# A change to a kernel

A Trainium2 kernel in raw Bass. Each change is traced through the code before it is run; then its result is given, and at the end why.

## The inputs

From the reference program:

~~~python
kernel_name = 'mk_hybrid_d1_jaxref_r4_875da4'
~~~

The reference program's inputs, by name, type and shape:

~~~text
L0_attn_a_x: float32 [16, 1024, 256]
L0_attn_a_W_in: float32 [256, 256]
L0_attn_a_b_in: float32 [256]
L0_attn_a_W_gx: float32 [256, 256]
L0_attn_a_b_gx: float32 [256]
L0_attn_a_W_ga: float32 [256, 256]
L0_attn_a_b_ga: float32 [256]
L0_attn_a_a_param: float32 [256]
L0_attn_a_W_out: float32 [256, 256]
L0_attn_a_b_out: float32 [256]
L0_attn_b_Wqkv: float32 [768, 256]
L0_attn_b_bqkv: float32 [768]
L0_attn_b_Wr: float32 [257, 16]
L0_attn_b_br: float32 [257]
L0_ffn_W_r: float32 [256, 256]
L0_ffn_W_k: float32 [256, 256]
L0_ffn_W_v: float32 [256, 256]
L0_ffn_mu_r: float32 [256]
L0_ffn_mu_k: float32 [256]
~~~

## The kernel

This version passes the check below. Parts that the changes do not touch are left out, as marked.

~~~python
from contextlib import ExitStack
import numpy as np
import concourse.bass as bass
from concourse import mybir
F32 = mybir.dt.float32
F16 = mybir.dt.float16
BF16 = mybir.dt.bfloat16
ALU = mybir.AluOpType
ACT = mybir.ActivationFunctionType
AX_X = mybir.AxisListType.X
P = 128
D = 256
NF = D // P
S = 1024
CH = 512
NC = S // CH
NT = CH // P
HEADS = 16
HD = D // HEADS
WIN = 128
R = 2 * WIN + 1
EPS = 1e-5
HP = 2
NPR = HEADS // HP
VW = 32
NTI = S // P
TW = 3 * P
WW = 2 * TW
TR = 4 * P
LO = TW
# ... lines 31 to 38 stand in the diff
R_FAR = R_ONE + 2
R_MAX = R_FAR + 4
ROW_MAX = 2 * HD
ROW_LO = ROW_MAX + 1
ROW_ONE = ROW_LO + HD
ROW_FAR = ROW_ONE + 2
ROWS = ROW_FAR + 4
def dram(t, offset, ap):
    return bass.AP(tensor=t.tensor, offset=offset, ap=ap)
class Pool:
    def __init__(self, nc, ctx):
        self.nc, self.ctx = nc, ctx
    def sb(self, name, shape, dt=F32):
        return self.ctx.enter_context(self.nc.sbuf_tensor(name, shape, dt))
    def ps(self, name, shape):
        return self.ctx.enter_context(self.nc.psum_tensor(name, shape, F32))
    def sems(self, names):
        return [self.ctx.enter_context(self.nc.semaphore(n)) for n in names.split()]
PRODUCTS_HI, PRODUCTS_LO = ((0, 0), (0, 1)), ((1, 0),)
def feature_major(pe, banks, w, x, ready, free, wait_hi, wait_lo):
    wait_hi()
    for products in (PRODUCTS_HI, PRODUCTS_LO):
        if products is PRODUCTS_LO:
            wait_lo()
        for o in range(NF):
            if products is PRODUCTS_HI:
                free(o)
            for f in range(NF):
                for px, pw in products:
                    mm = pe.matmul(banks[o][:], w[:, pw, f, o * P:(o + 1) * P], x[:, px, f, :],
                                   start=(px == 0 and pw == 0 and f == 0), stop=(px == 1 and f == NF - 1),
                                   skip_group_check=True)
            if products is PRODUCTS_LO:
                mm.then_inc(ready, 1)
def token_major(pe, banks, w, x, ready, free, wait_hi, wait_lo):
    wait_hi()
    for products in (PRODUCTS_HI, PRODUCTS_LO):
        if products is PRODUCTS_LO:
            wait_lo()
        for h in range(2):
            if products is PRODUCTS_HI:
                free(h)
            for t in (2 * h, 2 * h + 1):
                for f in range(NF):
                    for px, pw in products:
                        mm = pe.matmul(banks[h][:, (t % 2) * D:(t % 2 + 1) * D], x[:, px, f, t * P:(t + 1) * P],
                                       w[:, pw, f, :], start=(px == 0 and pw == 0 and f == 0 and t % 2 == 0),
                                       stop=(px == 1 and f == NF - 1), skip_group_check=True)
            if products is PRODUCTS_LO:
                mm.then_inc(ready, 1)
class Norm:
    def __init__(self, m, tag, low=False):
# ... lines 91 to 96 left out
        self.stats_done, self.rstd_done, self.norm_done, self.tr_ready, self.tr_copied = m.sems(" ".join(
            f"{tag}_{n}" for n in "stats_done rstd_done norm_done tr_ready tr_copied".split()))
        if low:
            self.tr_low, = m.sems(f"{tag}_tr_low")
    def dve_stats(self, dve, u, c, src):
        for t in range(NT):
            dve.bn_stats(self.stats[c][:, t, :], src[:, t, :]).then_inc(self.stats_done, 1)
# ... lines 104 to 107 left out
    def pool_rstd(self, pool, u, c, eps, minus_half):
        pool.wait_ge(self.stats_done, u * 2 * NT + 2 * NT)
        pool.tensor_tensor(self.ve[c][:], self.mv[c][:, :, 1], eps[:], ALU.add).then_inc(self.rstd_done, 1)
        pool.wait_ge(self.rstd_done, u * 2 + 1)
        pool.tensor_tensor(self.rstd[c][:], self.ve[c][:], minus_half[:], ALU.pow).then_inc(self.rstd_done, 1)
    def dve_apply(self, dve, u, c, src):
        dve.wait_ge(self.rstd_done, u * 2 + 2)
        for t in range(NT):
            dve.tensor_scalar(self.xn[c][:, t, :], src[:, t, :], self.mv[c][:, t, 0:1],
# ... lines 117 to 124 left out
    def act_copy(self, act, u, c, banks, dst):
        for f in range(NF):
            act.wait_ge(self.tr_ready, u * NF + f + 1)
            act.activation(dst[:, f, :], banks[f][:], ACT.Identity).then_inc(self.tr_copied, 1)
# ... lines 129 to 132 left out
class Ffn:
    def __init__(self, m, tag, tr_banks, banks, v_banks, w):
# ... lines 135 to 145 left out
        self.hi_done, self.lo_done, self.ka_hi, self.ka_lo = m.sems(
            f"{tag}_hi_done {tag}_lo_done {tag}_ka_hi {tag}_ka_lo")
        (self.zeroed, self.before_set, self.diff_done, self.mixed, self.r_ready, self.r_done, self.k_ready,
         self.k_done, self.ka_done, self.v_ready, self.rv_done, self.x_done) = m.sems(" ".join(
# ... lines 150 to 160 left out
    def dve_mix(self, dve, u, b, c):
# ... lines 162 to 167 left out
        for dst, mu in ((self.xk, self.w["mu_k"]), (self.xr, self.w["mu_r"])):
            if dst is self.xr:
                wait_pos(dve, self.lo_done, u * 2)
            for f in range(NF):
                dve.scalar_tensor_tensor(dst[:, f, :], self.diff[:, f, :], mu[:, f:f + 1],
                                         self.xt[c][:, f, 0:CH], ALU.mult, ALU.add).then_inc(self.mixed, 1)
    def act_high(self, act, u, n):
        src, dst = ((self.xk, self.xk2), (self.xr, self.xr2), (self.ka, self.ka2))[n]
# ... lines 176 to 179 left out
        act.activation(dst[:, 0], src[:], ACT.Identity).then_inc(self.ka_hi if n == 2 else self.hi_done, 1)
    def pool_low(self, pool, u, n):
        src, dst = ((self.xk, self.xk2), (self.xr, self.xr2), (self.ka, self.ka2))[n]
# ... lines 183 to 212 left out
    def dve_out(self, dve, u, x):
        for h in range(2):
            dve.wait_ge(self.r_done, u * 2 + h + 1)
            dve.wait_ge(self.v_ready, u * 2 + h + 1)
            dve.scalar_tensor_tensor(self.rv[:, 2 * h:2 * h + 2, :], self.tr[:, 2 * h:2 * h + 2, :], 1.0,
                                     self.v_banks[h][:].rearrange("p (t d) -> p t d", t=2),
                                     ALU.add, ALU.mult).then_inc(self.rv_done, 1)
        dve.wait_ge(self.rv_done, u * 2 + 2)
        dve.scalar_tensor_tensor(x[:], self.rv[:], 0.5, x[:], ALU.mult, ALU.add).then_inc(self.x_done, 1)
        dve.wait_ge(self.x_done, u + 1)
def split_weights(act, dve, w32, w16, copied, split, done, engine):
    for i, n in enumerate(w16):
# ... lines 225 to 228 left out
        else:
            dve.wait_ge(copied, i + 1)
            dve.tensor_tensor(w16[n][:, 1], w32[n][:], w16[n][:, 0], ALU.subtract).then_inc(split, 1)
def rows(w):
    return w.rearrange("(f p) n -> p f n", p=P)
def project(nc, a, scr, nb):
    with ExitStack() as ctx:
# ... lines 236 to 248 left out
        ident = m.sb("pj_ident", [P, P])
# ... lines 250 to 263 left out
        hh = [m.sb(f"pj_h{c}", [P, NF, CH]) for c in range(2)]
        lt = m.sb("pj_lt", [P, 2, NF, CH], F16)
        qh, ql, kh, kl = [m.sb(f"pj_{n}", [P, NF, CH], F16) for n in ("qh", "ql", "kh", "kl")]
# ... lines 267 to 271 left out
        x_loaded = m.sems("x_loaded0 x_loaded1")
        w_copied, w_split, xin_lo, h_hi, h_lo = m.sems("w_copied w_split xin_lo h_hi h_lo")
        x2_stored = m.sems("x2_stored0 x2_stored1")
# ... lines 275 to 294 left out
        def _(sp):
# ... lines 296 to 302 left out
            def body(u, b, c, on, nxt):
                if on[1]:
                    c1, b1 = 1 - c, b - (1 - c)
# ... lines 306 to 335 left out
        def _(pool):
# ... lines 337 to 346 left out
            def body(u, b, c, on, nxt):
                if isinstance(u, int) and u == 0:
                    ln1.pool_rstd(pool, 0, 0, eps, minus_half)
                if on[0]:
                    pool.wait_ge(x_loaded[c], b * 16 + 16)
                    if on[2]:
                        pool.wait_ge(x2_stored[c], b * 16)
                        pool.wait_ge(ln3.norm_done, (u - 1) * NT)
                    pool.tensor_tensor(xb[c][:], xl[c][:], b_out[:].unsqueeze(1).to_broadcast([P, NT, D]), ALU.add)\
                        .then_inc(bias_added, 1)
                if on[1]:
                    ffn.pool_low(pool, u - 1, 0)
                    ffn.pool_low(pool, u - 1, 1)
                    ffn.pool_square(pool, u - 1)
                if nxt >= 1:
                    ln1.pool_rstd(pool, u + 1, 1 - c, eps, minus_half)
                if on[1]:
                    ffn.pool_low(pool, u - 1, 2)
                if on[0]:
                    pool.wait_ge(h_hi, u + 1)
                    pool.tensor_tensor(h2[:, 1], hh[c][:], h2[:, 0], ALU.subtract).then_inc(h_lo, 1)
                if on[1]:
                    ln3.pool_rstd(pool, u - 1, 1 - c, eps, minus_half)
                if on[0]:
                    ffn.ln.pool_rstd(pool, u, c, eps, minus_half)
            rounds(pool, body)
        @block.scalar
        def _(act):
# ... lines 375 to 382 left out
            def body(u, b, c, on, nxt):
# ... lines 384 to 446 left out
        def _(dve):
# ... lines 448 to 451 left out
            dve.scalar_tensor_tensor(decay[:], v["a_param"][:], 0.0, sp_c[:], ALU.max, ALU.add).then_inc(sp_step, 1)
# ... lines 453 to 459 left out
            def split(u, hi, lo, hi_done, lo_done, bb, stored, bk):
                for o in range(NF):
                    dve.wait_ge(hi_done, u * NF + o + 1)
                    if o == 0:
                        wait_pos(dve, stored, u * 32)
                    dve.scalar_tensor_tensor(lo[:, o, :], bk[o][:], bb[:, o:o + 1], hi[:, o, :], ALU.add,
                                             ALU.subtract).then_inc(lo_done, 1)
            def body(u, b, c, on, nxt):
# ... lines 468 to 474 left out
                if on[0]:
                    dve.wait_ge(gx_done, u * NF + NF)
                    dve.scalar_tensor_tensor(tgx[:], tgx[:], 1.0, xin[:], ALU.add, ALU.mult).then_inc(xg_done, 1)
# ... lines 478 to 481 left out
                if on[0]:
# ... lines 483 to 485 left out
                    dve.tensor_scalar(zz[:], zz[:], 1.0, 0.0, ALU.add, ALU.max).then_inc(z_done, 1)
# ... lines 487 to 525 left out
                if on[0]:
                    for h in range(2):
                        dve.wait_ge(y_ready, u * 2 + h + 1)
                        dve.wait_ge(bias_added, u + 1)
                        dve.tensor_tensor(xb[c][:, 2 * h:2 * h + 2, :],
                                          bank[6 + h][:].rearrange("p (t d) -> p t d", t=2),
                                          xb[c][:, 2 * h:2 * h + 2, :], ALU.add).then_inc(x1_done, 1)
# ... lines 533 to 539 left out
            rounds(dve, body)
        @block.tensor
        def _(pe):
# ... lines 543 to 547 left out
            def body(u, b, c, on, nxt):
# ... lines 549 to 552 left out
                if on[2]:
                    ln3.pe_transpose(pe, u2, c, bank[0:2], ident,
# ... lines 555 to 559 left out
                if on[1]:
                    ffn.ln.pe_transpose(pe, u - 1, 1 - c, bank[4:6], ident,
# ... lines 562 to 579 left out
                if nxt >= 1:
                    ln1.pe_transpose(pe, u + 1, 1 - c, bank[2:4], ident,
                                     lambda f: pe.wait_ge(ga_done, u * NF + f + 1))
                if on[2]:
                    pe.wait_ge(ql_done, u2 * NF + NF)
                    for f in range(NF):
                        for qq in (qh, ql):
                            for ff in (far_h, far_l):
                                mm = pe.matmul(bank[0][0:32, :], ff[:, f, :], qq[:, f, :],
                                               start=(f == 0 and qq is qh and ff is far_h),
                                               stop=(f == NF - 1 and qq is ql and ff is far_l))
                    mm.then_inc(f_ready, 1)
# ... lines 592 to 594 left out
                    token_major(pe, bank[6:8], w["W_out"], h2, y_ready,
                                lambda h: pe.wait_ge(*((ffn.rv_done, (u - 1) * 2 + h + 1) if on[1] else
                                                       (gx_done, u * NF + h + 1))),
                                lambda: pe.wait_ge(h_hi, u + 1), lambda: pe.wait_ge(h_lo, u + 1))
            ln1.pe_transpose(pe, 0, 0, bank[2:4], ident, lambda f: None)
            rounds(pe, body)
def wait_pos(eng, sem, value):
# ... lines 602 to 619 stand in the diff
        tab = [m.sb(f"at_tab{i}", [P, HP, TW]) for i in range(TGS)]
        win = [m.sb(f"at_win{i}", [P, HP, TW]) for i in range(NTI)]
        pt = [m.sb(f"at_p{i}", [P, S]) for i in range(PTS)]
        os_ = m.sb("at_os", [P, CH])
# ... lines 624 to 630 stand in the diff
        w_lo = m.sb("at_w_lo", [P, TW], F16)
        wt = m.sb("at_wt", [P, TW], F16)
        sel = m.sb("at_sel", [P, 2])
        one = m.sb("at_one", [P, 1])
        zeros = m.sb("at_zeros", [P, P - 1])
# ... lines 636 to 666 stand in the diff
                sp.dma_start(sel[r + ROW_ONE:r + ROWS, :], a["sel"][0:R_MAX - R_ONE, :]).then_inc(c_loaded, 16)
                sp.dma_start(sel[r + ROW_MAX:r + ROW_LO, :], a["sel"][R_MAX - R_ONE:R_MAX - R_ONE + 1, :]).then_inc(c_loaded, 16)
                sp.dma_start(w32[r + ROW_ONE:r + ROW_FAR, :], a["br_pad"].unsqueeze(0).to_broadcast([2, TW])).then_inc(c_loaded, 16)
                sp.dma_start(w32[r:r + 2 * HD, :], dram(a["wr_pad"], 0, [[TW, HD], [0, 2], [1, TW]])).then_inc(c_loaded, 16)
                sp.dma_start(w32[r + ROW_LO:r + ROW_ONE, :], a["wr_pad"]).then_inc(c_loaded, 16)
            sp.dma_start(dram(scr["tab"], 0, [[TR, P], [P * TR, HP * NTI], [1, P - 1]]),
                         zeros[:].unsqueeze(1).to_broadcast([P, HP * NTI, P - 1])).then_inc(zeros_written, 16)
            sp.wait_ge(wt_split, 3)
# ... lines 675 to 681 stand in the diff
                    r = hh * HB
                    sp.dma_start(qs[slot][r:r + 2 * HD, :],
                                 dram(scr["q"], n * pair + hh * S, [[HP * S, HD], [part, 2], [1, S]])).then_inc(q_loaded[slot], 16)
                    sp.dma_start(qs[slot][r + ROW_LO:r + ROW_ONE, :],
                                 dram(scr["q"], n * pair + hh * S, [[HP * S, HD], [1, S]])).then_inc(q_loaded[slot], 16)
                    sp.dma_start(qs[slot][r + ROW_FAR:r + ROWS, :],
                                 dram(scr["far"], n * (HP * S) + hh * S, [[nb * HEADS * S, 4], [1, S]])).then_inc(q_loaded[slot], 16)
            def load_k(n, slot):
                for hh in range(HP):
                    r = hh * HB
                    for v in (LEFT, RIGHT):
                        sp.dma_start(ks[slot][r:r + 2 * HD, v, :],
                                     dram(scr["k"], n * pair + hh * S, [[HP * S, HD], [0, 2], [1, S]])).then_inc(k_loaded[slot], 16)
                    sp.dma_start(ks[slot][r + ROW_LO:r + ROW_ONE, :, :],
                                 dram(scr["k"], part + n * pair + hh * S, [[HP * S, HD], [0, 2], [1, S]])).then_inc(k_loaded[slot], 16)
            def load_v(n, slot):
                sp.dma_start(vs[slot][:].rearrange("p t w -> p (t w)"),
                             dram(scr["v"], n * (P * NTI * HP * VW), [[NTI * HP * VW, P], [1, NTI * HP * VW]]))\
                  .then_inc(v_loaded[slot], 16)
            def write_tables(n, c):
                sp.wait_ge(tab_taken, n * STEPS + HP * c + HP)
                wait_pos(sp, win_loaded[c % TGS], rounds_of(n, c) * 16)
                sp.dma_start(dram(scr["tab"], c * HP * P * TR + P - 1, [[TR, P], [P * TR, HP], [1, TW]]),
                             tab[c % TGS][:]).then_inc(tab_written[c % TGS], 16)
            def read_windows(n, c):
                if isinstance(n, int) and n == 0 and c == 0:
                    sp.wait_ge(zeros_written, 16)
                sp.wait_ge(tab_written[c % TGS], rounds_of(n, c) * 16 + 16)
                sp.dma_start(win[c][:],
                             dram(scr["tab"], c * HP * P * TR + P - 1, [[TR - 1, P], [P * TR, HP], [1, TW]]))\
                  .then_inc(win_loaded[c % TGS], 16)
            def store_att(n):
# ... lines 714 to 772 stand in the diff
                c = u // HP
                if u % HP == 0:
                    wait_pos(act, tab_lo, (p - 1) * STEPS + HP * c + HP)
                    wait_pos(act, tab_written[c % TGS], rounds_of(p, c) * 16)
# ... lines 777 to 797 stand in the diff
            dve.tensor_scalar(w32s[:], w32[:], w32[:, 0:1], None, ALU.subtract).then_inc(wt_split, 1)
            dve.wait_ge(wt_split, 1)
            dve.tensor_copy(w_hi[:], w32s[:]).then_inc(wt_split, 1)
            dve.wait_ge(wt_split, 2)
            dve.tensor_tensor(w_lo[:], w32s[:], w_hi[:], ALU.subtract).then_inc(wt_split, 1)
            dve.tensor_copy(ident_h[:], ident[:]).then_inc(ident_set, 1)
            for s in range(NSL):
                for hh in range(HP):
                    r0, r1 = hh * HB + 32, (hh + 1) * HB
# ... lines 807 to 820 stand in the diff
                dve.reciprocal(rden[:].unsqueeze(3), out[:, :, :, HD:HD + 1]).then_inc(rden_done, 1)
                dve.wait_ge(rden_done, n + 1)
# ... lines 823 to 973 stand in the diff
        bank = [m.ps(f"fi_bank{i}", [P, CH]) for i in range(8)]
        w_names = ["ffn_wr", "ffn_wk", "ffn_wv"]
        w32 = {n: m.sb(f"fi_{n}_32", [P, NF, D]) for n in w_names}
        w = {n: m.sb(f"fi_{n}", [P, 2, NF, D], F16) for n in w_names}
        v = {n: m.sb(f"fi_{n}", [P, NF]) for n in ("mu_r", "mu_k")}
        ident = m.sb("fi_ident", [P, P])
# ... lines 980 to 982 left out
        at = [m.sb(f"fi_at{c}", [P, NPR, NT, HP * HD]) for c in range(2)]
        xb = [m.sb(f"fi_xb{i}", [P, NT, D]) for i in range(4)]
        ffn = Ffn(m, "f2", bank[6:8], bank[0:4], bank[4:6], {"wr": w["ffn_wr"], "wk": w["ffn_wk"], "wv": w["ffn_wv"], **v})
        w_loaded, consts_set, x3_done = m.sems("f2_w_loaded f2_consts_set x3_done")
        w_copied, w_split = m.sems("f2_w_copied f2_w_split")
        x_loaded = m.sems("x2_loaded0 x2_loaded1")
        out_stored = m.sems(" ".join(f"out_stored{i}" for i in range(4)))
        loads = [(w32[n], rows(a[n])) for n in w_names] + [(v[n], a[n]) for n in v] + [(ident, a["ident"])]
        w_all = 16 * len(loads)
        nu = nb * NC
        def rounds(eng, body):
            def at(u):
                body(u, u // 2, u % 2, u % 4, lambda d: (u + d) // 4, nu - 1 - u)
            for u in range(nu):
                at(u)
        block = ctx.enter_context(nc.Block())
        @block.sync
        def _(sp):
            for dst, src in loads:
                sp.dma_start(dst[:], src).then_inc(w_loaded, 16)
            def load_x(b, c):
# ... lines 1004 to 1006 left out
                sp.dma_start(at[c][:].rearrange("p r t v -> p r (t v)"),
                             dram(scr["att"], b * (NPR * P * NTI * HP * HD) + c * (NT * HP * HD),
                                  [[NTI * HP * HD, P], [P * NTI * HP * HD, NPR], [1, NT * HP * HD]]))\
# ... lines 1010 to 1015 left out
            def body(u, b, c, s, gen, nxt):
                if nxt >= 4:
                    sp.wait_ge(x3_done, u + 3)
                    load_x(b + 2, c)
                sp.wait_ge(ffn.x_done, u + 1)
                sp.dma_start(a["out"][b, c * CH:(c + 1) * CH, :].rearrange("(t p) d -> p t d", p=P), xb[s][:])\
                  .then_inc(out_stored[s], 16)
            rounds(sp, body)
# ... lines 1024 to 1026 left out
        def _(pool):
# ... lines 1028 to 1034 left out
            def body(u, b, c, s, gen, nxt):
                ffn.pool_square(pool, u)
                if nxt >= 2:
                    ffn.ln.pool_rstd(pool, u + 2, c, eps, minus_half)
                ffn.pool_low(pool, u, 2)
                if nxt >= 1:
                    ffn.pool_low(pool, u + 1, 0)
                    ffn.pool_low(pool, u + 1, 1)
            rounds(pool, body)
        @block.scalar
        def _(act):
# ... lines 1046 to 1050 left out
            def body(u, b, c, s, gen, nxt):
                ffn.act_k(act, u)
                if nxt >= 1:
                    ffn.act_input(act, u + 1, 1 - c)
                ffn.act_high(act, u, 2)
                wait_pos(act, ffn.rv_done, u * 2)
                ffn.act_r(act, u)
                if nxt >= 1:
                    ffn.act_high(act, u + 1, 0)
                    ffn.act_high(act, u + 1, 1)
            rounds(act, body)
        @block.vector
        def _(dve):
# ... lines 1064 to 1066 left out
            def x3_of(u, b, c, s, gen):
                dve.wait_ge(x_loaded[c], b * 32 + 32)
                wait_pos(dve, out_stored[s], gen * 16)
                dve.tensor_tensor(xb[s][:].rearrange("p t (r v) -> p t r v", r=NPR),
                                  xl[c][:].rearrange("p t (r v) -> p t r v", r=NPR),
                                  at[c][:].rearrange("p r t v -> p t r v"), ALU.add).then_inc(x3_done, 1)
# ... lines 1073 to 1079 left out
            def body(u, b, c, s, gen, nxt):
                if nxt >= 2:
                    x3_of(u + 2, b + 1, c, (s + 2) % 4, gen(2))
                if nxt >= 1:
                    ffn.dve_mix(dve, u + 1, b + c, 1 - c)
                if nxt >= 2:
                    ffn.ln.dve_apply(dve, u + 2, c, xb[(s + 2) % 4])
                ffn.dve_out(dve, u, xb[s])
            rounds(dve, body)
        @block.tensor
        def _(pe):
# ... lines 1091 to 1093 left out
            def body(u, b, c, s, gen, nxt):
                def before(done):
                    return lambda i: wait_pos(pe, done, u * 2 - 1 + i) if not isinstance(u, int) or u > 0 else None
                ffn.pe_k(pe, u, before(ffn.k_done))
                if nxt >= 1:
                    ffn.ln.pe_transpose(pe, u + 1, 1 - c, bank[6:8], ident,
                                        lambda f: pe.wait_ge(ffn.ln.tr_copied, u * NF + f + 1))
                ffn.pe_r(pe, u, before(ffn.r_done))
                ffn.pe_v(pe, u, before(ffn.rv_done))
# ... lines 1103 to 1120 left out
def _layout(x, W_in, b_in, W_gx, b_gx, W_ga, b_ga, a_param, W_out, b_out, Wqkv, bqkv, Wr, br, W_r, W_k, W_v, mu_r, mu_k):
    w = Wqkv.reshape(HEADS, 3, HD, D)
    bb = bqkv.reshape(HEADS, 3, HD)
    at = np.clip(np.arange(TW), 0, R - 1)
# ... lines 1125 to 1134 left out
    pick = np.zeros((P, HP * (HD + 1)), np.float32)
    for hh in range(HP):
# ... lines 1137 to 1170 left out
~~~

## The check

Each version is built for the chip and then run in the instruction-level simulator with its race detector on. The run must end, and the outputs must be finite and agree with the reference within bounds. A version can fail by a data race, a semaphore race, a deadlock, NaN or inf, wrong values, a read of memory that it has not written, or a refusal by the build. The simulator fills memory that was never written with NaN and refuses most reads of bytes that still belong to an earlier tile.

## Change 1, to the kernel above

~~~diff
--- before.py
+++ after.py
@@ -31,8 +31,9 @@
 STEPS = NTI * HP
 HB = 64
 NSL = 3
-TLAG = 4
+NQ = 4
 MLEAD = 2
+HALF = S // 2
 PTS = 8
 TGS = 4
 R_ONE = 3 * HD
@@ -602,18 +603,17 @@
     if not isinstance(value, int) or value > 0:
         eng.wait_ge(sem, value)
 LEFT, RIGHT = range(2)
-def variants(i, j0, j1):
-    runs = ((LEFT, j0, min(j1, i + 2)), (RIGHT, max(j0, i + 2), j1))
-    return [(v, a, b) for v, a, b in runs if a < b]
+def alternate(x, n):
+    return [y for y in range(n, NTI, 2) if abs(y - x) <= 1]
 def attend(nc, a, scr, nb):
     npairs = nb * NPR
     with ExitStack() as ctx:
         m = Pool(nc, ctx)
         st = [m.ps(f"at_st{i}", [P, S]) for i in range(2)]
-        mx_bank = [m.ps(f"at_mx{i}", [P, CH]) for i in range(2)]
+        mx_bank = m.ps("at_mx", [P, HP * CH])
         tab_bank = m.ps("at_tab_bank", [P, CH])
         o_bank = m.ps("at_o", [P, CH])
-        qs = [m.sb(f"at_q{i}", [P, S], F16) for i in range(NSL)]
+        qs = [m.sb(f"at_q{i}", [P, S], F16) for i in range(NQ)]
         ks = [m.sb(f"at_k{i}", [P, 2, S], F16) for i in range(NSL)]
         vs = [m.sb(f"at_v{i}", [P, NTI, HP * VW]) for i in range(NSL)]
         pos = [m.sb(f"at_pos{i}", [P, NTI, HP, WW], F16) for i in range(NSL)]
@@ -624,7 +624,7 @@
         rden = m.sb("at_rden", [P, NTI, HP])
         att = m.sb("at_att", [P, NTI, HP * HD])
         mx = [m.sb(f"at_mx_sb{i}", [P, 2, HP * NT]) for i in range(2)]
-        mneg = [m.sb(f"at_mneg{i}", [P, HP * NT], F16) for i in range(2)]
+        mneg = [m.sb(f"at_mneg{i}", [P, NT, P], F16) for i in range(2)]
         w32 = m.sb("at_w32", [P, TW])
         w32s = m.sb("at_w32s", [P, TW])
         w_hi = m.sb("at_w_hi", [P, TW], F16)
@@ -636,31 +636,32 @@
         ident = m.sb("at_ident", [P, P])
         ident_h = m.sb("at_ident_h", [P, P], F16)
         (blank, one_set, c_loaded, zeros_written, rows_set, ident_set, wt_split, wt_loaded, tab_ready, tab_taken,
-         tab_hi, tab_lo, mx_done, mneg_done, mrow_ready, mrow_set, st_ready, exp_done, av_done, o_copied,
+         tab_hi, tab_lo, mx_ready, mx_done, mneg_done, mrow_ready, mrow_set, st_ready, exp_done, av_done, o_copied,
          out_ready, rden_done, att_done, att_stored) = m.sems(
              "blank one_set c_loaded zeros_written rows_set ident_set wt_split wt_loaded tab_ready tab_taken "
-             "tab_hi tab_lo mx_done mneg_done mrow_ready mrow_set st_ready exp_done av_done o_copied "
+             "tab_hi tab_lo mx_ready mx_done mneg_done mrow_ready mrow_set st_ready exp_done av_done o_copied "
              "out_ready rden_done att_done att_stored")
-        mx_ready = m.sems("mx_ready0 mx_ready1")
-        q_loaded, k_loaded, v_loaded = [m.sems(" ".join(f"{n}_loaded{i}" for i in range(NSL))) for n in "qkv"]
+        q_loaded = m.sems(" ".join(f"q_loaded{i}" for i in range(NQ)))
+        k_loaded, v_loaded = [m.sems(" ".join(f"{n}_loaded{i}" for i in range(NSL))) for n in "kv"]
         tab_written, win_loaded = [m.sems(" ".join(f"{n}{c}" for c in range(TGS))) for n in ("tab_written", "win_loaded")]
-        def table_of(n, s):
-            return (n + 2, s - TLAG) if s >= TLAG else (n + 1, STEPS - TLAG + s)
         TURNS = (STEPS // 2 - MLEAD, STEPS - MLEAD)
         def rounds_of(n, c):
             return n * (NTI // TGS) + c // TGS
         def max_of(n, s):
             return (n + 1, s + MLEAD) if s + MLEAD < STEPS else (n + 2, s + MLEAD - STEPS)
-        def turns(eng, body):
-            def at(n):
-                on = {d: 0 <= n + d < npairs for d in (-1, 0, 1, 2)}
-                body(n, n % NSL, lambda k: (n + k) // NSL, on)
+        def values_at(s):
+            if s < 2:
+                return [(-1, STEPS - 2 + s)]
+            if s < 5:
+                return []
+            return [(0, x) for x in range(2 * (s - 5), 2 * (s - 5) + 2)] if s < 8 else [(0, s - 2)]
+        def turns(body):
             for n in range(-2, npairs + 1):
-                at(n)
+                body(n, lambda d, n=n: 0 <= n + d < npairs)
         block = ctx.enter_context(nc.Block())
         @block.sync
         def _(sp):
-            sp.wait_ge(blank, 4)
+            sp.wait_ge(blank, 6)
             sp.dma_start(ident[:], a["ident"]).then_inc(c_loaded, 16)
             for hh in range(HP):
                 r = hh * HB
@@ -675,7 +676,7 @@
             for hh in range(HP):
                 for w, r0, r1 in ((w_hi, 0, ROW_MAX), (w_lo, ROW_LO, ROW_ONE), (w_hi, ROW_ONE, ROW_ONE + 1), (w_lo, ROW_ONE + 1, ROW_FAR)):
                     sp.dma_start(wt[hh * HB + r0:hh * HB + r1, :], w[hh * HB + r0:hh * HB + r1, :]).then_inc(wt_loaded, 16)
-            sp.wait_ge(rows_set, 6 * NSL)
+            sp.wait_ge(rows_set, 2 * NQ + 4 * NSL)
             part, pair = nb * D * S, HP * HD * S
             def load_q(n, slot):
                 for hh in range(HP):
@@ -714,59 +715,58 @@
                 sp.wait_ge(att_done, n + 1)
                 sp.dma_start(dram(scr["att"], n * (P * NTI * HP * HD), [[NTI * HP * HD, P], [1, NTI * HP * HD]]),
                              att[:].rearrange("p t w -> p (t w)")).then_inc(att_stored, 16)
-            def body(n, j, gen, on):
+            def body(n, on):
+                if n == -2:
+                    load_q(0, 0)
+                    load_q(1, 1)
                 for s in range(STEPS):
-                    if s == 0 and on[2]:
-                        if on[-1]:
-                            sp.wait_ge(st_ready, n * STEPS)
-                        load_q(n + 2, (j + 2) % NSL)
-                    if s == 3 and on[2]:
-                        load_k(n + 2, (j + 2) % NSL)
-                        if on[-1]:
-                            sp.wait_ge(av_done, n * NTI)
-                        load_v(n + 2, (j + 2) % NSL)
-                    if s == 6 and on[-1]:
+                    if s == 0 and n > -2 and on(3):
+                        wait_pos(sp, st_ready, n * STEPS)
+                        load_q(n + 3, (n + 3) % NQ)
+                    if s == 0 and n == -2 and on(2):
+                        load_q(2, 2)
+                    if s == 3 and on(2):
+                        wait_pos(sp, st_ready, n * STEPS)
+                        load_k(n + 2, (n + 2) % NSL)
+                        wait_pos(sp, av_done, n * STEPS)
+                        load_v(n + 2, (n + 2) % NSL)
+                    if s == 6 and on(-1):
                         store_att(n - 1)
                     if s % HP == 1:
-                        for back, put in ((2, read_windows), (0, write_tables)):
-                            if s - back >= TLAG:
-                                d, c = 2, (s - back - TLAG) // HP
-                            else:
-                                d, c = 1, (STEPS + s - back - TLAG) // HP
-                            if on[d]:
-                                if put is read_windows:
-                                    read_windows(n + d, c)
-                                else:
-                                    write_tables(n + d, c)
-            turns(sp, body)
+                        c = (s - 3) // HP
+                        if c >= 0 and on(2):
+                            read_windows(n + 2, c)
+                        if c < 0 and on(1):
+                            read_windows(n + 1, NTI - 1)
+                        if on(2):
+                            write_tables(n + 2, s // HP)
+            turns(body)
             sp.wait_ge(att_stored, 16 * npairs)
         @block.gpsimd
         def _(pool):
             pool.memset(w32[:], 0.0).then_inc(blank, 1)
             pool.memset(sel[:], 0.0).then_inc(blank, 1)
             pool.memset(wt[:], 0.0).then_inc(blank, 1)
+            for h in range(2):
+                pool.memset(mneg[h][:], 0.0).then_inc(blank, 1)
             pool.memset(one[:], 1.0).then_inc(one_set, 1)
             pool.wait_ge(one_set, 1)
-            def body(n, j, gen, on):
-                for s in range(STEPS):
-                    p, u = table_of(n, s)
-                    d = 2 if s >= TLAG else 1
-                    if not on[d]:
-                        continue
+            def split(p):
+                wait_pos(pool, st_ready, (p - 2) * STEPS)
+                for u in range(STEPS):
                     c, hh = u // HP, u % HP
-                    part, src = pos[(j + d) % NSL][:, c, hh, :], win[c][:, hh, :]
-                    if u == 0:
-                        wait_pos(pool, st_ready, (p - 2) * STEPS)
+                    part, src = pos[p % NSL][:, c, hh, :], win[c][:, hh, :]
                     if hh == 0:
                         pool.wait_ge(win_loaded[c % TGS], rounds_of(p, c) * 16 + 16)
                     pool.tensor_tensor(part[:, 0:TW], src[:], one[:].to_broadcast([P, TW]), ALU.mult).then_inc(tab_hi, 1)
                     pool.wait_ge(tab_hi, p * STEPS + u + 1)
                     pool.tensor_tensor(part[:, LO:WW], src[:], part[:, 0:TW], ALU.subtract).then_inc(tab_lo, 1)
-            turns(pool, body)
+            for p in range(npairs):
+                split(p)
         @block.scalar
         def _(act):
             def copy_o(n):
-                act.wait_ge(av_done, n * NTI + NTI)
+                act.wait_ge(av_done, n * STEPS + STEPS)
                 act.activation(os_[:], o_bank[:], ACT.Identity).then_inc(o_copied, 1)
             def take_table(p, u):
                 act.wait_ge(tab_ready, p * STEPS + u + 1)
@@ -777,21 +777,23 @@
                 act.activation(tab[c % TGS][:, u % HP, :], tab_bank[:, 0:TW], ACT.Identity).then_inc(tab_taken, 1)
             def exp(n, s):
                 act.wait_ge(st_ready, n * STEPS + s + 1)
-                wait_pos(act, av_done, n * NTI + s // HP + 1 - PTS // HP)
+                wait_pos(act, av_done, n * STEPS + s + 1 - PTS)
                 act.activation(pt[s % PTS][:], st[s % 2][:], ACT.Exp).then_inc(exp_done, 1)
-            def body(n, j, gen, on):
+            def body(n, on):
                 for s in range(STEPS):
-                    if s == 2 and on[-1]:
+                    if s == 2 and on(-1):
                         copy_o(n - 1)
-                    if on[2 if s >= TLAG else 1]:
-                        take_table(*table_of(n, s))
-                    if on[0]:
+                    if s not in TURNS and on(2):
+                        take_table(n + 2, s)
+                    if on(0):
                         exp(n, s)
-            turns(act, body)
+                    if s in TURNS and on(2):
+                        take_table(n + 2, s)
+            turns(body)
         @block.vector
         def _(dve):
             dve.memset(zeros[:], 0.0).then_inc(blank, 1)
-            for s in range(NSL):
+            for s in range(NQ):
                 for hh in range(HP):
                     dve.memset(qs[s][hh * HB + 32:(hh + 1) * HB, :], 1.0).then_inc(rows_set, 1)
             dve.wait_ge(c_loaded, 11 * 16)
@@ -807,14 +809,15 @@
                     for v in range(2):
                         dve.tensor_copy(ks[s][r0:r1, v, :], sel[r0:r1, v:v + 1].to_broadcast([32, S])).then_inc(rows_set, 1)
             def negate(n, h):
-                dve.wait_ge(mx_done, n * 2 * STEPS + (h + 1) * STEPS)
-                dve.tensor_tensor(mneg[h][:], mx[h][:, 0, :], mx[h][:, 1, :], ALU.min).then_inc(mneg_done, 1)
-            def set_mrow(n, slot, h):
+                dve.wait_ge(mx_done, n * STEPS + (h + 1) * (STEPS // 2))
+                wait_pos(dve, mrow_ready, n * 2 + h - 1)
+                dst = mneg[h][:].rearrange("p t (hh w) -> p hh t w", hh=HP)[:, :, :, ROW_MAX]
+                both = [mx[h][:, kh, :].rearrange("p (hh t) -> p hh t", hh=HP) for kh in range(2)]
+                dve.tensor_tensor(dst, both[0], both[1], ALU.min).then_inc(mneg_done, 1)
+            def set_mrow(n, h):
                 dve.wait_ge(mrow_ready, n * 2 + h + 1)
-                for hh in range(HP):
-                    r = hh * HB + ROW_MAX
-                    row = qs[slot][r:r + 1, h * CH:(h + 1) * CH]
-                    dve.tensor_tensor(row, tab_bank[r:r + 1, :], row, ALU.add).then_inc(mrow_set, 1)
+                row = qs[n % NQ][:, h * CH:(h + 1) * CH]
+                dve.tensor_tensor(row, tab_bank[:], row, ALU.add).then_inc(mrow_set, 1)
             def normalise(n):
                 dve.wait_ge(out_ready, n + 1)
                 out = o_bank[:, 0:NTI * HP * (HD + 1)].rearrange("p (x h v) -> p x h v", x=NTI, h=HP)
@@ -823,151 +826,141 @@
                 wait_pos(dve, att_stored, n * 16)
                 dve.tensor_tensor(att[:].rearrange("p x (h v) -> p x h v", h=HP), out[:, :, :, 0:HD],
                                   rden[:].unsqueeze(3).to_broadcast([P, NTI, HP, HD]), ALU.mult).then_inc(att_done, 1)
-            def body(n, j, gen, on):
+            def body(n, on):
                 for s in range(STEPS):
-                    if s in TURNS and on[1]:
-                        set_mrow(n + 1, (j + 1) % NSL, TURNS.index(s))
-                    if s == 4 and on[-1]:
+                    if s in TURNS and on(1):
+                        set_mrow(n + 1, TURNS.index(s))
+                    if s == 4 and on(-1):
                         normalise(n - 1)
                     p, w = max_of(n, s)
-                    if on[1 if s + MLEAD < STEPS else 2]:
+                    if on(p - n):
                         i, kh = w // 2, w % 2
-                        for hh in range(HP):
-                            col = hh * NT + i % NT
-                            dve.wait_ge(mx_ready[hh], p * STEPS + w + 1)
-                            dve.tensor_reduce(mx[i // NT][:, kh, col:col + 1], mx_bank[hh][:], AX_X, ALU.max, negate=True)\
-                               .then_inc(mx_done, 1)
-                        if w == STEPS // 2 - 1:
-                            negate(p, 0)
-                        if w == STEPS - 1:
-                            negate(p, 1)
-            turns(dve, body)
+                        dve.wait_ge(mx_ready, p * STEPS + w + 1)
+                        dve.tensor_reduce(mx[i // NT][:, kh, i % NT::NT], mx_bank[:].rearrange("p (hh c) -> p hh c", hh=HP),
+                                          AX_X, ALU.max, negate=True).then_inc(mx_done, 1)
+                        if w % (STEPS // 2) == STEPS // 2 - 1:
+                            negate(p, w // (STEPS // 2))
+            turns(body)
         @block.tensor
         def _(pe):
             pe.wait_ge(c_loaded, 11 * 16)
             pe.wait_ge(ident_set, 1)
-            pe.wait_ge(rows_set, 6 * NSL)
+            pe.wait_ge(rows_set, 2 * NQ + 4 * NSL)
             pe.wait_ge(wt_loaded, 8 * 16)
-            def near_of(jt, half):
-                return [i for i in range(half * NT, (half + 1) * NT) if abs(i - jt) <= 1]
-            def scores_main(n, slot, s):
+            def tiles(t, r0, v=None):
+                x = t[r0:r0 + ROWS, :] if v is None else t[r0:r0 + ROWS, v, :]
+                return x.rearrange("p (t two c) -> p two t c", two=2, c=P)
+            def scores_main(n, s):
                 jt, half = s // 2, s % 2
+                q, k = qs[n % NQ], ks[n % NSL]
                 if s == 0:
-                    pe.wait_ge(mrow_set, n * 4 + 4)
+                    pe.wait_ge(mrow_set, n * 2 + 2)
                 wait_pos(pe, exp_done, n * STEPS + s - 1)
-                i0, i1 = half * NT, (half + 1) * NT
-                cut = min(max(jt - 1, i0), i1)
-                runs = [(v, ia, ib) for v, ia, ib in ((RIGHT, i0, cut), (LEFT, cut, i1)) if ia < ib]
-                for at, (v, ia, ib) in enumerate(runs):
+                cut = len([i for i in range(half, NTI, 2) if i < jt - 1])
+                runs = [(v, ta, tb) for v, ta, tb in ((RIGHT, 0, cut), (LEFT, cut, NT)) if ta < tb]
+                for at, (v, ta, tb) in enumerate(runs):
                     for hh in range(HP):
-                        r0, c0 = hh * HB, hh * CH - i0 * P
-                        mm = pe.matmul(st[s % 2][:, c0 + ia * P:c0 + ib * P], ks[slot][r0:r0 + ROWS, v, jt * P:(jt + 1) * P],
-                                       qs[slot][r0:r0 + ROWS, ia * P:ib * P], start=(at == 0), stop=True, skip_group_check=True)
-                if not near_of(jt, half):
-                    mm.then_inc(st_ready, 1)
-            def scores_near(slot, s):
+                        r0 = hh * HB
+                        pe.matmul(st[s % 2][:, hh * CH + ta * P:hh * CH + tb * P].rearrange("p (t c) -> p t c", c=P),
+                                  k[r0:r0 + ROWS, v, jt * P:(jt + 1) * P], tiles(q, r0)[:, half, ta:tb, :],
+                                  start=(at == 0), stop=True, skip_group_check=True)
+            def scores_near(n, s):
                 jt, half = s // 2, s % 2
                 for hh in range(HP):
-                    for i in near_of(jt, half):
-                        w0, col = (jt - i + 1) * P, hh * CH + (i - half * NT) * P
+                    for i in alternate(jt, half):
+                        w0, col = (jt - i + 1) * P, hh * CH + (i // 2) * P
                         for x in (0, LO):
-                            mm = pe.matmul(st[s % 2][:, col:col + P], pos[slot][:, i, hh, x + w0:x + w0 + P], ident_h[:],
+                            mm = pe.matmul(st[s % 2][:, col:col + P], pos[n % NSL][:, i, hh, x + w0:x + w0 + P], ident_h[:],
                                            start=False, stop=(x == LO), skip_group_check=True)
-                if near_of(jt, half):
-                    mm.then_inc(st_ready, 1)
-            def window_of(i, kh):
-                ja, jb = max(kh * NT, i - 1), min((kh + 1) * NT, i + 2)
-                return (ja, jb) if ja < jb else None
-            def maxima_main(n, slot, w, gen):
+                mm.then_inc(st_ready, 1)
+            def maxima_main(n, w):
                 i, kh = w // 2, w % 2
+                q, k = qs[n % NQ], ks[n % NSL]
                 if w == 0:
-                    pe.wait_ge(k_loaded[slot], (gen + 1) * 6 * 16)
-                j0 = kh * NT
-                runs = variants(i, j0, j0 + NT)
-                for at, (v, ja, jb) in enumerate(runs):
+                    pe.wait_ge(k_loaded[n % NSL], (n // NSL + 1) * 6 * 16)
+                wait_pos(pe, mx_done, n * STEPS + w)
+                cut = len([j for j in range(kh, NTI, 2) if j < i + 2])
+                runs = [(v, ta, tb) for v, ta, tb in ((LEFT, 0, cut), (RIGHT, cut, NT)) if ta < tb]
+                for at, (v, ta, tb) in enumerate(runs):
                     for hh in range(HP):
-                        if at == 0:
-                            wait_pos(pe, mx_done, n * 2 * STEPS + 2 * w + hh - 1)
                         r0 = hh * HB
-                        mm = pe.matmul(mx_bank[hh][:, (ja - j0) * P:(jb - j0) * P], qs[slot][r0:r0 + ROWS, i * P:(i + 1) * P],
-                                       ks[slot][r0:r0 + ROWS, v, ja * P:jb * P], start=(at == 0), stop=True, skip_group_check=True)
-                        if window_of(i, kh) is None and at == len(runs) - 1:
-                            mm.then_inc(mx_ready[hh], 1)
-            def maxima_near(n, slot, w):
+                        pe.matmul(mx_bank[:, hh * CH + ta * P:hh * CH + tb * P].rearrange("p (t c) -> p t c", c=P),
+                                  q[r0:r0 + ROWS, i * P:(i + 1) * P], tiles(k, r0, v)[:, kh, ta:tb, :],
+                                  start=(at == 0), stop=True, skip_group_check=True)
+            def maxima_near(n, w):
                 i, kh = w // 2, w % 2
                 if kh == 0:
                     pe.wait_ge(tab_lo, n * STEPS + HP * i + HP)
-                window = window_of(i, kh)
-                if window is not None:
-                    ja, jb = window
-                    for hh in range(HP):
-                        pe.matmul(mx_bank[hh][:, (ja - kh * NT) * P:(jb - kh * NT) * P], ident_h[:],
-                                  pos[slot][:, i, hh, (ja - i + 1) * P:(jb - i + 1) * P],
-                                  start=False, stop=True, skip_group_check=True).then_inc(mx_ready[hh], 1)
-            def table(n, slot, u, gen):
+                js = alternate(i, kh)
+                b0, b1 = js[0] - i + 1, js[-1] - i + 2
+                for hh in range(HP):
+                    c0 = hh * CH + (js[0] // 2) * P
+                    mm = pe.matmul(mx_bank[:, c0:c0 + len(js) * P].rearrange("p (t c) -> p t c", c=P), ident_h[:],
+                                   pos[n % NSL][:, i, hh, 0:TW].rearrange("p (b c) -> p b c", c=P)[:, b0:b1:2, :],
+                                   start=False, stop=True, skip_group_check=True)
+                mm.then_inc(mx_ready, 1)
+            def table(n, u):
                 i, hh = u // HP, u % HP
                 if u == 0:
-                    pe.wait_ge(q_loaded[slot], (gen + 1) * 6 * 16)
+                    pe.wait_ge(q_loaded[n % NQ], (n // NQ + 1) * 6 * 16)
                 wait_pos(pe, tab_taken, n * STEPS + u)
                 r0, r1 = hh * HB, hh * HB + ROW_FAR
-                pe.matmul(tab_bank[:, 0:TW], qs[slot][r0:r1, i * P:(i + 1) * P], wt[r0:r1, :], start=True, stop=True)\
+                pe.matmul(tab_bank[:, 0:TW], qs[n % NQ][r0:r1, i * P:(i + 1) * P], wt[r0:r1, :], start=True, stop=True)\
                   .then_inc(tab_ready, 1)
             def turn_maxima(n, h, tables):
                 pe.wait_ge(mneg_done, n * 2 + h + 1)
                 pe.wait_ge(tab_taken, tables)
                 for t in range(NT):
-                    for hh in range(HP):
-                        r = hh * HB + ROW_MAX
-                        mm = pe.matmul(tab_bank[r:r + 1, t * P:(t + 1) * P], mneg[h][:, hh * NT + t:hh * NT + t + 1], ident_h[:],
-                                       start=True, stop=True, skip_group_check=True)
+                    mm = pe.matmul(tab_bank[:, t * P:(t + 1) * P], mneg[h][:, t, :], ident_h[:],
+                                   start=True, stop=True, skip_group_check=True)
                 mm.then_inc(mrow_ready, 1)
-            def values(n, slot, jt, gen):
-                if jt == 0:
-                    pe.wait_ge(v_loaded[slot], (gen + 1) * 16)
+            def values(n, x):
+                jt, half = x // 2, x % 2
+                if x == 0:
+                    pe.wait_ge(v_loaded[n % NSL], (n // NSL + 1) * 16)
                     wait_pos(pe, att_done, n)
-                pe.wait_ge(exp_done, n * STEPS + HP * jt + HP)
+                pe.wait_ge(exp_done, n * STEPS + x + 1)
                 for hh in range(HP):
-                    for half in range(2):
-                        r0 = (2 * hh + half) * VW
-                        mm = pe.matmul(o_bank[r0:r0 + VW, :], vs[slot][:, jt, hh * VW:(hh + 1) * VW],
-                                       pt[(2 * jt + half) % PTS][:, hh * CH:(hh + 1) * CH], start=(jt == 0),
+                    for q2 in range(2):
+                        r0 = (2 * hh + q2) * VW
+                        mm = pe.matmul(o_bank[r0:r0 + VW, half * 2 * P:(half + 1) * 2 * P], vs[n % NSL][:, jt, hh * VW:(hh + 1) * VW],
+                                       pt[x % PTS][:, hh * CH + q2 * 2 * P:hh * CH + (q2 + 1) * 2 * P], start=(x == 0),
                                        stop=(jt == NTI - 1), skip_group_check=True)
                 mm.then_inc(av_done, 1)
             def outputs(n):
                 pe.wait_ge(o_copied, n + 1)
-                pick = ident[:].rearrange("p (hh half w) -> p half hh w", hh=HP, half=2)[:, :, :, 0:HD + 1]
-                out = o_bank[:, 0:NTI * HP * (HD + 1)].rearrange("p (half t hh v) -> p t half hh v", half=2, t=NT, hh=HP)
-                for t in range(NT):
-                    mm = pe.matmul(out[:, t], os_[:, t * P:(t + 1) * P], pick, start=True, stop=True)
+                pick = ident[:].rearrange("p (hh q2 w) -> p q2 hh w", hh=HP, q2=2)[:, :, :, 0:HD + 1]
+                out = o_bank[:, 0:NTI * HP * (HD + 1)].rearrange("p (q2 tt half hh v) -> p half tt q2 hh v", q2=2, tt=2, half=2, hh=HP)
+                for half in range(2):
+                    for tt in range(2):
+                        x = half * 2 + tt
+                        mm = pe.matmul(out[:, half, tt], os_[:, x * P:(x + 1) * P], pick, start=True, stop=True)
                 mm.then_inc(out_ready, 1)
-            def body(n, j, gen, on):
+            def body(n, on):
                 for s in range(STEPS):
-                    pm, wm = max_of(n, s)
-                    dm = 1 if s + MLEAD < STEPS else 2
-                    pt_, ut = table_of(n, s)
-                    dt = 2 if s >= TLAG else 1
-                    if on[0]:
-                        scores_main(n, j % NSL, s)
-                    if on[dt]:
-                        if s - 1 in TURNS and on[1]:
-                            pe.wait_ge(mrow_set, (n + 1) * 4 + 2 * TURNS.index(s - 1) + 2)
-                        table(pt_, (j + dt) % NSL, ut, gen(dt))
-                    if on[dm]:
-                        maxima_main(pm, (j + dm) % NSL, wm, gen(dm))
-                        maxima_near(pm, (j + dm) % NSL, wm)
-                    if s in TURNS and on[1]:
-                        turn_maxima(n + 1, TURNS.index(s), pt_ * STEPS + ut + 1 if on[dt] else npairs * STEPS)
-                    if on[0]:
-                        scores_near(j % NSL, s)
-                    if s == 1 and on[-1]:
-                        values(n - 1, (j - 1) % NSL, NTI - 1, gen(-1))
-                    if s == 3 and on[-1]:
+                    p, w = max_of(n, s)
+                    turn = s in TURNS and on(1)
+                    if on(0):
+                        scores_main(n, s)
+                    if s not in TURNS and on(2):
+                        table(n + 2, s)
+                    if turn:
+                        turn_maxima(n + 1, TURNS.index(s), min(n + 2, npairs) * STEPS + (s if on(2) else 0))
+                    if on(p - n):
+                        maxima_main(p, w)
+                        maxima_near(p, w)
+                    if on(0):
+                        scores_near(n, s)
+                    if s == 3 and on(-1):
                         outputs(n - 1)
-                    if s == 5 and on[0]:
-                        values(n, j % NSL, 0, gen(0))
-                    if s % 2 == 1 and s >= 5 and on[0]:
-                        values(n, j % NSL, (s - 3) // 2, gen(0))
-            turns(pe, body)
+                    for d, x in values_at(s):
+                        if on(d):
+                            values(n + d, x)
+                    if s in TURNS and on(2):
+                        if turn:
+                            pe.wait_ge(mrow_set, (n + 1) * 2 + TURNS.index(s) + 1)
+                        table(n + 2, s)
+            turns(body)
 def finish(nc, a, scr, nb):
     with ExitStack() as ctx:
         m = Pool(nc, ctx)
~~~

### Trace

1. Hunks in order.
 - Constants: `TLAG` goes, `NQ = 4`, `HALF` arrive; STEPS = 16, TURNS = (6, 14), MLEAD = 2.
 - `variants` becomes `alternate`; the two `mx_bank` tensors become one [P, 1024] tensor of two banks; `qs` gets 4 slots.
 - `mneg` grows to [P, 4, 128] F16; `mx_ready` becomes one semaphore; `q_loaded` has 4.
 - SP: blank 6, rows_set 2*NQ + 4*NSL, new load and table schedule.
 - Pool: memsets of `mneg`, split loop by pair.
 - ACT: `av_done` counted per step, order of `take_table` at TURNS.
 - DVE: `negate` writes a strided fp16 view; `set_mrow` covers 128 partitions; one reduce per step.
 - PE: interleaved halves, whole-partition turn, `values` per step, `outputs` rearranged.

2. Space. `qs` adds 2048 B, and `mneg` grows from 16 B to 1024 B each, about 2 KiB more. Together about 4 KiB per partition. The printed large tiles are: qs 8192, ks 12288, vs 3*8*64*4 = 6144, pos 3*8*2*768*2 = 73728, tab 4*2*384*4 = 12288, win 8*3072 = 24576, pt 8*4096 = 32768, os_ 2048, and small ones near 10 KiB. The sum is near 178 KiB, below about 208. PSUM is st 4 banks, mx 2, tab 1, o 1, which makes 8. This fits.

3. Startup counts. Pool gives five blank increments (w32, sel, wt, two mneg) and DVE gives one for zeros: 6. rows_set: 4*2 = 8 from qs, then 3 slots * 2 heads * 2 variants = 12, total 20 = 2*4 + 4*3. Both waits match. PE reads `mneg` after `mneg_done`; is the Pool memset ordered before DVE's write? DVE reaches `negate` after waiting `c_loaded` at 176, and those DMAs follow SP's wait on blank 6. The order holds, and PE's own `c_loaded` wait covers its read.

4. Row layout. R_ONE = 48; HD = 16, ROW_MAX = 32, ROW_LO = 33, ROW_ONE = 49, ROW_FAR = 51, ROWS = 55, HB = 64. `mneg` columns are `hh*64 + 32`. The view `"p t (hh w) -> p hh t w"` gives w = 64, index 32, shape [P,2,4]; `both` is [P,2,4]. The fp16 output has a stride, and its memory is SBUF. `mx[...][:, kh, i % NT::NT]` selects columns i%4 and i%4+4: column hh*4 + t. This agrees with `both`.

5. `set_mrow` now adds `tab_bank[:]` to all 128 partitions of a q half. The matmul has lhsT `mneg[h][:, t, :]` [128 K,128 M], rhs ident_h, so output row m, column c is mneg[c, t, m]. Rows other than 32 and 96 are zero. Adding fp32 zero to an fp16 value and rounding back is exact. Is the old row 32 of q zero? Memset writes 1.0 to rows 32 to 63. In the old code the row was also added to `row`, so its base value is the same. But do reloads restore it? `load_q` writes rows 0-31, 33-48 and 51-54, not row 32 in the visible lines.

 Lines 675 to 681 are shown, and the kernel prints `load_q` in full. `load_q` has three printed DMAs per head; `q_loaded` waits for 6*16 = 96, which is 3 per head * 2. So row 32 is not reloaded. Is it accumulated across generations?

6. For pair 0 in slot 0, row 32 becomes base + (-max0). Pair 4 reuses slot 0 and row 32 holds the old value. The maxima for pair 4 are computed with q rows r0 to r0+55, row 32 included, against k row 32. With `sel[r + ROW_MAX]` loaded from the last row of a["sel"], ks row 32 holds a per-variant value copied from sel, presumably 1. The maxima then are of score + old row, and the addition of the negated maximum yields old - max(score + old) = -max(score). The accumulation therefore corrects itself, which explains why `row` is an operand. The first generation has base 1.0, handled likewise. fp16 rounding is applied to negated maxima and to the sum in both versions. The table matmul reads rows to ROW_FAR with `wt` row 32 zero, since `wt` is loaded for 0-31 and 33 up. This closes.

7. Non-finite risk in the 128-row add: rows 55 to 63 of q are 1.0 and finite; add zero leaves them. But `set_mrow` writes q rows while who reads them? It runs after `mrow_ready`, for n+1, when PE at steps 6 and 14. Half 0 covers columns 0-511 of qs[n+1], that is tiles i = 0..3. Readers on PE of pair n+1 are `table` (n+1 done earlier), maxima, and `scores_main`, which waits `mrow_set` first. At s = 6, TURN 0: the maxima of `max_of(n,6)` is pair n+1, w = 8, i = 4, columns 512 on. Earlier w 0 to 7 read tiles 0 to 3, complete since `negate` waits `mx_done`. At s = 14, p = n+2, w = 0: another slot. Tables of pair n+1: done at turn n-1, steps to 15; tab_taken awaited. No overlap in bytes.

8. `mneg_done` at PE: turn at s = 6 needs (n+1)*2+1, produced after maxima w = 7 at s = 5 (6+2 = 8 is at s = 6, so w = 7 is s = 5). DVE order: s = 6 set_mrow first, and negate(p,0) at s = 5. `negate` waits `mrow_ready >= n*2+h-1`. For pair n', h = 0: 2n'-1 is turn 1 half 0 of pair n'-1, already past; h = 1: 2n'. The same-buffer reader is (n'-1, h), count 2(n'-1)+h+1 = 2n'+h-1. Exact.

9. tab_bank. At s = 6, PE waits `tab_taken >= min(n+2, np)*16 + s`: tables of n+2 up to u = 5 taken. ACT takes u = 5 at s = 5. Then the turn writes, `table(n+2,6)` waits `mrow_set >= (n+1)*2+1`. The next `table(7)` waits tab_taken 7. At s = 6 without on(1) (n = -2): plain. ACT at step 6: exp then take_table. PE order at step 6: scores_main, turn, maxima, scores_near, values, table. ACT exp(n,6) needs scores_near(6), before the table. DVE set_mrow(6) needs the turn only. No cycle. With on(2) false, tables = npairs*16, all taken. The set_mrow for the last pairs is followed by no table; the second turn at s = 14 writes tab_bank: is half 0's read ordered? `turn_maxima(n+1,1)` waits `mneg_done` 2(n+1)+2, and DVE issues set_mrow(h=0) at s = 6 before negate(h=1) at s = 13. VectorE is strict FIFO, though completion is the matter; the intervening reduces and negate's wait on mx_done of its own later reduces follow that op. The deep pipeline order of one queue makes completion precede; the earlier passing version has the same chain. When on(2), the table wait covers it directly.

10. mx_bank: `maxima_main` waits `mx_done >= n*16+w`, one reduce per step; a single tensor serves serially. Reduce writes [P,2] with input [P,2,512] over two banks. `maxima_near`: alternate(i,kh) always nonempty? i = 0, kh = 1: j = 1. i = 7, kh = 0: 6. Yes. i = 2, kh = 1: j = 1, 3, b0 = 0, b1 = 3, step 2 gives blocks 0, 2. i = 2, kh = 0: j = 2, b 1:2. i = 7, kh = 0: b 0:1. Good. Are two `start=True` run pairs placed correctly? `at == 0` starts each hh in its own bank; second runs find cleared bits and overwrite on disjoint columns. For the heads, r0 = 0 and 64 with 55 rows: row tiles differ, but the banks differ as well. In `scores_near` K is 128 over pos while the main ones are 64-row tiles, the same PE order.

11. o_bank: start for x == 0 only, writing columns 0-255 of each quadrant and clearing the whole bank's bits there. x = 1 writes columns 256-511 with start False: bits clear, overwrite. Each of four quadrants gets one start. But does the simulator's group checking permit? `skip_group_check=True`. Within half, `pt` column hh*512 + q2*256 + c is tile t = 2*q2 + c/128, query tile i = 2t + half = 4*q2 + 2*tt + half. `outputs`: os_ column block x = half*2 + tt; out index "(q2 tt half hh v)", so position 4q2+2tt+half. Matches. Output AP `[p, q2, hh, v]` has 3 free dims, matching pick [p, q2, hh, 17]; first start at each x clears bits, and nothing accumulates.

12. PTS. exp(n,s) waits av_done n*16+s-7: values x = s-8 freed pt[s%8]. values_at: s=5: x 0,1; 6: 2,3; 7: 4,5; s>=8: s-2; s = 0,1: 14, 15 of n-1. values(x = s-2) waits exp s-2. exp(n,8) needs av_done 1, done at s = 5. exp(n+1,0) waits n*16+16-7 = 9. Good. copy_o at ACT s = 2 waits av_done 16 total, given at PE s = 1; outputs at s = 3; values at s = 5 wait att_done n. ACT exp(n,2) follows copy_o, no cycle.

13. q slots. `load_q(n+3)` at turn n waits st_ready n*16: slot (n+3)%4 last used by n-1, done. `table(n+2)` at turn n uses q loaded at turn n-1. Turn -2: loads 0, 1, then 2 at s = 0; turn -1 loads 2? n = -1 loads n+3 = 2 again if on(3). 14. Step 13 followed through. The line `if s == 0 and n == -2 and on(2): load_q(2, 2)` loads pair 2 into slot 2. In turn n = -1, `if s == 0 and n > -2 and on(3)` holds, since -1+3 = 2 is below npairs (at least 8), and `load_q(n + 3, (n + 3) % NQ)` is `load_q(2, 2)` again. Its guard, `wait_pos(sp, st_ready, -16)`, emits no wait. Does anything order the two loads? Between them SP waits for `tab_taken`, `tab_written`, `win_loaded` and `zeros_written`; none is a wait on `q_loaded[2]` itself. PE's first wait on it is `table(2, 0)` in turn 0. The DMA page of the Trainium skill says two DMAs on one queue are not ordered without the completion semaphore. So the same SBUF bytes of `qs[2]` have two writes, with no wait on `q_loaded[2]` between them.

15. The reader fares no better. `table(2, 0)` waits for 1*96, while twelve DMAs bring 192 in all. The first six can meet the wait alone. Later, pair 6 waits for (6//4+1)*96 = 192, which the duplicate has already supplied. The duplicate also lets different increments meet the wait, a semaphore race of the same origin.

16. Remaining places, briefly. `load_k(n+2)` waits st_ready n*16, which covers the scores of n-1. `load_v(n+2)` waits av_done n*16 at s = 3, after PE's values(n-1, 15) at s = 1. `split(p)` waits st_ready (p-2)*16, pos slot p%3 last read by pair p-3. These close. Windows are written before read with tab_written counts 16 per round.

17. Weighing: the interleaved arithmetic closes, and the double load of pair 2 stands on every schedule. The overlapping writes come first, in turn -1, before any wait on `q_loaded[2]` can be misread in turn 0. The forecast is a data race on `qs[2]`; a semaphore race on `q_loaded[2]` is the second candidate.

Verdict before the run: it fails with a data race (chance of passing: 7 in 100).

### Result

The version failed with a semaphore race.

~~~text
SemaphoreRace: PE (I-48405) waits for semaphore $205 q_loaded2 >= 96, which can be met by SP (I-14915) (incremented it to 48), SP (I-14916) (incremented it to 64), SP (I-14917) (incremented it to 80), SP (I-14918) (incremented it to 96) and also by SP (I-14963) (incremented it to 144), SP (I-14964) (incremented it to 160), SP (I-14965) (incremented it to 176), SP (I-14966) (incremented it to 192): on hardware the wait may pass after either.
~~~

## Trying a fix

Steps 14 and 15 found this. Both SP groups on `q_loaded2`, up to 96 and up to 192, are `load_q(2, 2)`, issued in turns -2 and -1; PE's wait for 96 is `table(2, 0)`. Pair 2 needs one load, so the added special case must go.

~~~diff
--- before.py
+++ after.py
@@ -724,6 +724,4 @@
                         wait_pos(sp, st_ready, n * STEPS)
                         load_q(n + 3, (n + 3) % NQ)
-                    if s == 0 and n == -2 and on(2):
-                        load_q(2, 2)
                     if s == 3 and on(2):
                         wait_pos(sp, st_ready, n * STEPS)
~~~

The general branch still loads pair 2 in turn -1, before `table(2, 0)` in turn 0. Slot 2 then receives 96 per generation, and pair 6 is loaded only after `st_ready` reaches 48, past pair 2's reads. Slots 0, 1 and 3 already have one load per pair. No space or wait is added. The remaining risk is a second fault in the interleaved banks or the whole-partition turn, which the early stop would have hidden. Chance of passing: 80 in 100.

The patched version passed the check.

The run confirms that one load of pair 2 is enough and that the check ends with no second fault; the patched version was not run on a chip. The patch cures the fault: slot 2 now gets one load per pair. It gives up only the turn -2 prefetch of pair 2, keeps the four slots and the rest of the change, and no other printed place repeats the slip.

## Why change 1 failed

For a wait for at least a count that DMA increments of 16 each meet, a further such increment that it did not count is safe only when it is ordered after the wait or after the increments that were counted. The message applies this rule to the two loads: the second is ordered after neither. Before the change, one branch, `if s == 0 and on[2]` with `load_q(n + 2, ...)`, loaded each pair exactly once.

Whether a chip is exposed is not shown (not run). The Trainium skill's DMA page says that DMAs in flight on one semaphore can fill each other's counts before the data has landed. Pair 2's duplicate carries identical source data, but pair 6 waits for a count already supplied.

The trace in hindsight. Step 17 went wrong. It says "The overlapping writes come first, in turn -1, before any wait on `q_loaded[2]` can be misread", assuming that these writes conflict and are reported, as a data race. Steps 14 and 15 already held the reported fault, which step 17 ranked second. The message does not report the overlapping writes; it does not show how the check treats them. The patched version has neither, because only the turn -1 load of pair 2 remains.

Step 9 closes the last pairs with "The deep pipeline order of one queue makes completion precede", which the Vector page does not grant as a general rule; the same lines stand in the patched version, which passed.

To carry over. When a change adds a prologue load beside a rotating prefetch, list every (pair, slot) load for the first turns and compare the summed increments with the count its waits expect. If a second load on one slot's semaphore is ordered neither after the wait for the first load nor after the increments that this wait counts, expect a semaphore race at that wait, unless an earlier fault ends the run.
